# A change to a kernel

A Trainium2 kernel in raw Bass. Each change is traced through the code before it is run; then its result is given, and at the end why.

## The inputs

From the reference program:

~~~python
kernel_name = 'mk_adj_preln_d2_adj_r2_aa3cb6'
~~~

The reference program's inputs, by name, type and shape:

~~~text
x: float32 [128, 128, 128]
adj: float32 [128, 128]
L0_gnn_W1: float32 [128, 128]
L0_gnn_b1: float32 [128]
L0_gnn_W2: float32 [128, 128]
L0_gnn_b2: float32 [128]
L1_gnn_Wg0: float32 [128, 128]
L1_gnn_bg0: float32 [128]
L1_gnn_Wg1: float32 [128, 128]
L1_gnn_bg1: float32 [128]
L1_gnn_Wih: float32 [4, 512, 128]
L1_gnn_Whh: float32 [4, 512, 128]
L1_gnn_bih: float32 [4, 512]
L1_gnn_bhh: float32 [4, 512]
~~~

## The kernel

This version passes the check below. Parts that the changes do not touch are left out, as marked.

~~~python
from contextlib import ExitStack
import concourse.bass as bass
from concourse import mybir
F32 = mybir.dt.float32
ALU = mybir.AluOpType
ACT = mybir.ActivationFunctionType
AX_X = mybir.AxisListType.X
N = 128
F = 16
LEAF = 16
LEVELS = 4
SPLITS = [[64], [32, 96], [16, 48, 80, 112]]
LANES = 2 * LEVELS
QR_SWEEPS = 16
DEFLATE = 8.0 * 2.0 ** -24
QR_EPS2 = (2.0 ** -24) ** 2
TINY = 1e-30
QR_PER = 88
RAYLEIGH_CLIP = 4e-5
REGULAR = 1e-12
REFINES = 2
BATCH, D = 128, 128
GB = 4
STREAMS = 4
ROUNDS = BATCH // (GB * STREAMS)
GW = GB * D
SKIPS = 4
LN_EPS = 1e-5
GATE_I, GATE_F, GATE_G, GATE_O = range(4)
TWIST = N // 2
HALF = GW // 2
CELLS = [(1, 0, 0, N // 2), (1, 0, N // 2, N // 2)] + [(p, j, 0, N // p) for p in range(2, SKIPS + 1) for j in range(p)]
class Tally:
    def __init__(self, sem, base=0):
        self.sem, self.base, self.n = sem, base, 0
    def did(self, ins):
        ins.then_inc(self.sem, 1)
        self.n += 1
        return self.n
    def last(self, eng):
        eng.wait_ge(self.sem, self.base + self.n)
def build(nc, t_in, out):
    with ExitStack() as ctx:
        def sb(name, shape, dt=F32):
            return ctx.enter_context(nc.sbuf_tensor(name, shape, dt))
        def sem(name):
            return ctx.enter_context(nc.semaphore(name))
        banks = [ctx.enter_context(nc.psum_tensor(f"bank{i}", [128, 512], F32)) for i in range(8)]
        adj = sb("adj", [N, N])
        ident = sb("ident", [N, N + 1])
# ... lines 51 to 56 left out
        A = sb("A", [N, N])
# ... lines 58 to 67 left out
        PV = sb("PV", [N, 8 * GW])
        RC = sb("RC", [N, N * LANES])
        BIG = sb("BIG", [N, 8 * GW])
# ... lines 71 to 73 left out
        U = sb("U", [N, N])
        UT = sb("UT", [N, N])
        QT = sb("QT", [N, N])
        cnt = sb("cnt", [N, F])
        XG = sb("XG", [N, F])
# ... lines 79 to 81 left out
        EV = sb("EV", [N, LEVELS, N])
# ... lines 83 to 85 left out
        X = sb("X", [N, BATCH, D])
        stats = sb("stats", [N, BATCH, 6])
        ln = sb("ln", [N, 4, BATCH])
# ... lines 89 to 93 left out
        bias = sb("bias", [N, 4 * SKIPS])
        W1, W2, Wg0, Wg1 = sb("W1", [N, D]), sb("W2", [N, D]), sb("Wg0", [N, D]), sb("Wg1", [N, D])
        b1 = sb("b1", [N, 1])
        b2B, bg0B, bg1B = sb("b2B", [N, D]), sb("bg0B", [N, D]), sb("bg1B", [N, D])
        G0 = sb("G0", [N, N])
        spare = sb("spare", [N, 16 * GW])
        w_nat = spare[:, 0:2 * SKIPS * 4 * D].rearrange("n (c p g h) -> n c p g h", c=2, p=SKIPS, g=4)
        X_CHUNKS = 4
# ... lines 102 to 105 left out
        w_turned = sem("w_turned")
        w_kept = sem("w_kept")
        small_turned = sem("small_turned")
        ln_var = sem("ln_var")
        ln_dev = sem("ln_dev")
        ln_done = sem("ln_done")
        eig_done = sem("eig_done")
        def per_stream(name):
            return [sem(f"{name}{i}") for i in range(STREAMS)]
        h_ready, agg_ready, agg_kept, hid_ready, relu_ready = map(per_stream, ("h", "agg", "aggk", "hid", "relu"))
        out_ready, out_kept, back_ready, x1_ready = map(per_stream, ("o", "ok", "back", "x1"))
        h1_ready, mix_ready, mix_kept, lin_ready, lin_kept = map(per_stream, ("h1", "mix", "mixk", "lin", "link"))
        y_ready, z_ready, z_kept, conv_ready, H_ready = map(per_stream, ("y", "z", "zk", "conv", "H"))
        gates_ready, acts_ready, cell_part, cell_ready = map(per_stream, ("gates", "acts", "cellp", "cell"))
        tanh_ready, hidden_ready, turned_ready, sum_ready = map(per_stream, ("tanh", "hidden", "turned", "sum"))
        bn_done = sem("bn_done")
        PARTS = sum(2 for _, j, _, _ in CELLS if j)
        TURNS = [(c, i) for c in range(len(CELLS)) for i in range(STREAMS)]
# ... lines 124 to 139 left out
        to_pe = sem("to_pe")
        from_pe = sem("from_pe")
# ... lines 142 to 149 left out
        STEPS = N - 1
        def live(k):
            return slice(k + 1, N)
# ... lines 153 to 160 left out
        SIG, T0, R_ = (pick[:, c, 0:1] for c in range(3))
        pieces = [BIG[:, c * GW:(c + 1) * GW] for c in range(8)] + [PV[:, c * GW:(c + 1) * GW] for c in range(8)] \
            + [spare[:, c * GW:(c + 1) * GW] for c in range(16)]
        gI, gF, gG, gO, cS, HS, tS, hS = ([pieces[STREAMS * c + i] for i in range(STREAMS)] for c in range(8))
        hs = [ahead[:, i * GW:(i + 1) * GW] for i in range(STREAMS)]
        gate_out = {GATE_I: gI, GATE_G: gG, GATE_F: gF, GATE_O: gO}
        mixS, linS, yS, zS = gF, gG, gO, cS
        def batches(v):
            return v.rearrange("p (b t) -> p b t", b=GB)
        def nodes(v):
            return v.rearrange("p (n b) -> p n b", b=GB)
        def window(v, p, j, w0, nw):
            first = w0 * p + j
            return nodes(v)[:, first:first + (nw - 1) * p + 1:p, :]
        bank = [[banks[2 * i + c % 2][:] for c in range(4)] for i in range(STREAMS)]
        def gate(i, q, T):
            return banks[2 * i + (q in (GATE_F, GATE_O))][:, HALF * (q in (GATE_G, GATE_O)):][:, 0:T]
        x_dram = t_in["x"].rearrange("b n d -> n b d")
        out_dram = out.rearrange("b n d -> n b d")
        BN_LAG = 16
        @block.sync
        def _(sp):
            sp.dma_start(adj[:], t_in["adj"]).then_inc(adj_in, 16)
            for c in range(X_CHUNKS):
                r = slice(c * BATCH // X_CHUNKS, (c + 1) * BATCH // X_CHUNKS)
                sp.dma_start(X[:, r, :], x_dram[:, r, :]).then_inc(x_in[c], 16)
            for c, name in enumerate(("L1_gnn_Wih", "L1_gnn_Whh")):
                for p in range(SKIPS):
                    sp.dma_start(w_nat[:, c, p], t_in[name][p].rearrange("(g u) h -> u g h", g=4)).then_inc(weights_in, 16)
            for t, name in ((W1, "L0_gnn_W1"), (W2, "L0_gnn_W2"), (Wg0, "L1_gnn_Wg0"), (Wg1, "L1_gnn_Wg1")):
                sp.dma_start(t[:], t_in[name]).then_inc(small_in, 16)
            for t, name in ((b2B, "L0_gnn_b2"), (bg0B, "L1_gnn_bg0"), (bg1B, "L1_gnn_bg1")):
                sp.dma_start(t[:], t_in[name].rearrange("(a d) -> a d", a=1).to_broadcast([N, D])).then_inc(small_in, 16)
            sp.dma_start(b1[:], t_in["L0_gnn_b1"].rearrange("(d a) -> d a", a=1)).then_inc(small_in, 16)
            for c, name in enumerate(("L1_gnn_bih", "L1_gnn_bhh")):
                sp.dma_start(bias_nat[:, c, :], t_in[name].rearrange("p (g u) -> (p g) u", g=4)).then_inc(small_in, 16)
            with nc.sync.Fori(0, ROUNDS) as it:
                for i in range(STREAMS):
                    b = bass.ds(it * (STREAMS * GB) + i * GB, GB)
                    sp.wait_ge(sum_ready[i], it + 1)
                    sp.dma_start(out_dram[:, b, :], X[:, b, :]).then_inc(stored, 16)
            sp.wait_ge(stored, 16 * ROUNDS * STREAMS)
        @block.gpsimd
        def _(pool):
            p = Tally(consts)
            nc.gpsimd.memset(ones[:], 1.0).then_inc(pool_s, 1)
            pool.wait_ge(pool_s, 1)
            p.did(nc.gpsimd.affine_select(out=ident[:, 0:N], in_=ones[:], compare_op=ALU.is_equal, fill=0.0,
                                          base=0, pattern=[[-1, N]], channel_multiplier=1))
# ... lines 210 to 218 left out
            p.did(nc.gpsimd.memset(sg, 1.0))
            pool.wait_ge(consts, 7)
            pool.wait_ge(leaf_ready, 1)
            S = lambda i, n=1: sg[:, i:i + n]
            PAR, NEG1, HALF, P_, OG = 0, 2, 4, 14, 18
            q = Tally(pool_q)
            def op(ins):
                q.did(ins)
                q.last(pool)
# ... lines 228 to 231 left out
            TT = nc.gpsimd.tensor_tensor
            TS = nc.gpsimd.tensor_scalar
            with nc.gpsimd.Fori(0, QR_SWEEPS) as k:
                pool.sem_clear(pool_q)
                q = Tally(pool_q)
                def op(ins):
                    q.did(ins)
                    q.last(pool)
# ... lines 240 to 292 left out
                op(TT(d16[:, LEAF - 1:LEAF], SIG, gam[:, LEAF - 1:LEAF], ALU.add))
                assert q.n == QR_PER, q.n
            nc.gpsimd.tensor_copy(S(PAR), S(PAR)).then_inc(leaf_sign, 1)
        @block.scalar
        def _(act):
            act.wait_ge(rs_in, 1)
            nc.scalar.activation(m[5][:], m[4][:], ACT.Sqrt).then_inc(rs_out, 1)
            for k in range(STEPS):
                act.wait_ge(xb_ready, k + 1)
                nc.scalar.activation(sc[:, 0:1], banks[0][:, N:N + 1], ACT.Sqrt).then_inc(sigma_ready, 1)
                act.wait_ge(sign_ready, k + 1)
                nc.scalar.activation(uB[:, k % 2, live(k)], banks[0][:, live(k)], ACT.Copy).then_inc(row_ready, 1)
                act.wait_ge(u_ready, k + 1)
                nc.scalar.activation(Um[:, k:k + 1], u_c[:], ACT.Copy).then_inc(um_kept, 1)
            for c in range(2 * SKIPS):
                act.wait_ge(w_turned, c + 1)
                nc.scalar.activation(wT[:, c // SKIPS, c % SKIPS, :], banks[c % 2][:], ACT.Copy).then_inc(w_kept, 1)
            act.wait_ge(small_turned, 1)
            nc.scalar.activation(adjT[:], banks[0][:, 0:N], ACT.Copy).then_inc(w_kept, 1)
            nc.scalar.activation(bias[:], banks[0][:, N:N + 4 * SKIPS], ACT.Copy).then_inc(w_kept, 1)
            act.wait_ge(small_turned, 2)
            nc.scalar.activation(G0[:], banks[1][:, 0:N], ACT.Copy).then_inc(w_kept, 1)
            act.wait_ge(ln_var, 1)
            nc.scalar.activation(ln[:, 2, :], ln[:, 1, :], ACT.Sqrt).then_inc(ln_dev, 1)
            act.wait_ge(rs_in, 2)
            nc.scalar.activation(sc[:, 24:28], sc[:, 20:24], ACT.Sqrt).then_inc(rs_out, 1)
            def batch(it, i, b):
                return it * (STREAMS * GB) + (i * GB + b)
            def normalize(it, i, b, done):
                at = bass.ds(batch(it, i, b), 1)
                ins = nc.scalar.activation(hs[i][:, b * D:(b + 1) * D], X[:, at, :].rearrange("p b d -> p (b d)"),
                                           ACT.Relu, bias=ln[:, 3, at], scale=ln[:, 2, at])
                if b == GB - 1:
                    ins.then_inc(done[i], 1)
            def first_layer(it, more):
                for i in range(STREAMS):
                    act.wait_ge(hid_ready[i], it + 1)
                    nc.scalar.activation(linS[i], bank[i][1], ACT.Relu, bias=b1[:, 0:1]).then_inc(relu_ready[i], 1)
                if more:
                    for i in range(STREAMS):
                        for b in range(GB):
                            normalize(it + 1, i, b, h_ready)
            act.wait_ge(ln_done, 1)
            for i in range(STREAMS):
                for b in range(GB):
                    normalize(0, i, b, h_ready)
            with nc.scalar.Fori(0, ROUNDS - 1) as it:
                first_layer(it, True)
            first_layer(ROUNDS - 1, False)
            act.wait_ge(ln_var, 2)
            nc.scalar.activation(ln[:, 2, :], ln[:, 1, :], ACT.Sqrt).then_inc(ln_dev, 1)
            act.wait_ge(ln_done, 2)
            nc.scalar.activation(act_scratch[:], ln[:, 2, 0:1], ACT.Sigmoid).then_inc(tables, 1)
            for i in range(STREAMS):
                for b in range(GB):
                    normalize(0, i, b, h1_ready)
            def gates(it, c, i, qs):
                p, j, _, nw = CELLS[c]
                T = GB * nw
                for q in qs:
                    if q == GATE_F and j == 0:
                        continue
                    at = (p - 1) * 4 + q
                    last = nc.scalar.activation(gate_out[q][i][:, 0:T], gate(i, q, T),
                                                ACT.Tanh if q == GATE_G else ACT.Sigmoid, bias=bias[:, at:at + 1])
                if q == GATE_F:
                    last.then_inc(acts_ready[i], 1)
            def cell_tanh(it, c, i):
                T = GB * CELLS[c][3]
                act.wait_ge(cell_ready[i], it * len(CELLS) + c + 1)
                nc.scalar.activation(tS[i][:, 0:T], cS[i][:, 0:T], ACT.Tanh).then_inc(tanh_ready[i], 1)
            def second_layer(it, more):
                act.wait_ge(tables, it + 1)
                nc.scalar.activation(act_scratch[:], ln[:, 2, 0:1], ACT.Sigmoid).then_inc(tables, 1)
                for i in range(STREAMS):
                    act.wait_ge(lin_kept[i], it + 1)
                    nc.scalar.activation(yS[i], linS[i], ACT.Relu).then_inc(y_ready[i], 1)
                for i in range(STREAMS):
                    act.wait_ge(conv_ready[i], it + 1)
                    nc.scalar.activation(nodes(HS[i]).rearrange("p n b -> p b n"), batches(bank[i][0]),
                                         ACT.Relu).then_inc(H_ready[i], 1)
                todo = [(i, b) for i in range(STREAMS) for b in range(GB)] if more else []
                for n, (c, i) in enumerate(TURNS):
                    act.wait_ge(gates_ready[i], it * len(CELLS) + c + 1)
                    gates(it, c, i, (GATE_I, GATE_G, GATE_F))
                    if n:
                        cell_tanh(it, *TURNS[n - 1])
                    gates(it, c, i, (GATE_O,))
                    if todo and n % 2:
                        normalize(it + 1, *todo.pop(0), h1_ready)
                cell_tanh(it, *TURNS[-1])
            with nc.scalar.Fori(0, ROUNDS - 1) as it:
                second_layer(it, True)
            second_layer(ROUNDS - 1, False)
        B = [b[:, 0:N] for b in banks]
        M = [x[:] for x in m]
        @block.tensor
        def _(pe):
            n = [0]
            def mms(*jobs):
                n[0] += 1
                pe.wait_ge(to_pe, n[0])
                for j in jobs:
                    if len(j) == 2:
                        last = nc.tensor.transpose(j[0], j[1], ident[:, 0:N])
                    else:
                        last = nc.tensor.matmul(j[0], j[1], j[2], start=True, stop=True)
                last.then_inc(from_pe, 1)
            def householder(k):
                pe.wait_ge(x_ready, k + 1)
                nc.tensor.matmul(banks[0][:, k + 1:N + 1], ident[:, N:N + 1].to_broadcast([N, N]),
                                 ident[:, k + 1:N + 1], start=True, stop=True).then_inc(xb_ready, 1)
                pe.wait_ge(u_ready, k + 1)
                pe.wait_ge(a_ready, k + 1)
                nc.tensor.matmul(banks[1][:, live(k)], u_c[:].to_broadcast([N, N]), A[:, live(k)],
                                 start=True, stop=True).then_inc(pb_ready, 1)
                nc.tensor.matmul(banks[2][:, 0:1], A[:], u_c[:], start=True, stop=True).then_inc(p_ready, 1)
            mms((B[3], ones[:], M[0]))
            mms((B[3], M[6]))
# ... lines 412 to 425 left out
            mms((B[3], M[8], M[5]))
            pe.wait_ge(weights_in, 16 * 2 * SKIPS)
            for c in range(2 * SKIPS):
                if c >= 2:
                    pe.wait_ge(w_kept, c - 1)
                for q in range(4):
                    last = nc.tensor.transpose(banks[c % 2][:, q * D:(q + 1) * D], w_nat[:, c // SKIPS, c % SKIPS, q, :],
                                               ident[:, 0:N])
                last.then_inc(w_turned, 1)
            pe.wait_ge(small_in, 16 * 10)
            pe.wait_ge(w_kept, 2 * SKIPS)
            nc.tensor.transpose(banks[0][:, 0:N], adj[:], ident[:, 0:N])
            K = 4 * SKIPS
            nc.tensor.matmul(banks[0][:, N:N + K], bias_nat[:, 0, :], ident[0:K, 0:K], start=True, stop=False)
            nc.tensor.matmul(banks[0][:, N:N + K], bias_nat[:, 1, :], ident[0:K, 0:K],
                             start=False, stop=True).then_inc(small_turned, 1)
            pe.wait_ge(w_kept, 2 * SKIPS + 2)
            nc.tensor.matmul(banks[1][:, 0:N], bg0B[:], adjT[:], start=True, stop=True).then_inc(small_turned, 1)
            for f in range(F):
                pe.wait_ge(stv, f + 1)
                ins = nc.tensor.matmul(banks[6][:, 0:1], BIG[:, f * N:(f + 1) * N], ones[:, 0:1],
                                       start=(f == 0), stop=(f == F - 1))
            ins.then_inc(from_pe, 1)
            mms((B[3], V4[:, 0, :]), (banks[6][:, 0:1], sc[:, 30:31].to_broadcast([N, N]), ones[:, 0:1]))
            mms((B[3], M[1], QT[:]), (B[4], QT[:], M[1]), (banks[5][:, 0:1], QT[:], sc[:, 31:32]))
            for r in range(REFINES):
                mms((B[3], Lap[:], U[:]))
                mms((B[4], U[:], M[0]), (B[5], U[:], U[:]))
                mms((B[6], ones[:], M[5]))
                mms((B[3], UT[:], M[5]), (B[4], M[5], UT[:]))
            mms((banks[3][:, 0:1], U[:], sc[:, 32:33]))
            mms((B[4], UT[:]))
            pe.wait_ge(eig_done, 1)
            with nc.tensor.Fori(0, ROUNDS) as it:
                for i in range(STREAMS):
                    pe.wait_ge(h_ready[i], it + 1)
                    for b in range(GB):
                        last = nc.tensor.matmul(bank[i][0][:, b * N:(b + 1) * N], hs[i][:, b * D:(b + 1) * D], U[:],
                                                start=True, stop=True)
                    last.then_inc(agg_ready[i], 1)
                for i in range(STREAMS):
                    pe.wait_ge(agg_kept[i], it + 1)
                    nc.tensor.matmul(bank[i][1], W1[:], mixS[i], start=True, stop=True).then_inc(hid_ready[i], 1)
                for i in range(STREAMS):
                    pe.wait_ge(relu_ready[i], it + 1)
                    for b in range(GB):
                        last = nc.tensor.matmul(bank[i][2][:, b * D:(b + 1) * D], linS[i][:, b * N:(b + 1) * N], W2[:],
                                                start=True, stop=True)
                    last.then_inc(out_ready[i], 1)
                for i in range(STREAMS):
                    pe.wait_ge(out_kept[i], it + 1)
                    nc.tensor.matmul(bank[i][3], UT[:], zS[i], start=True, stop=True).then_inc(back_ready[i], 1)
            def mix(it, i):
                pe.wait_ge(h1_ready[i], it + 1)
                for b in range(GB):
                    last = nc.tensor.matmul(bank[i][0][:, b * N:(b + 1) * N], hs[i][:, b * D:(b + 1) * D], adjT[:],
                                            start=True, stop=True)
                last.then_inc(mix_ready[i], 1)
            def turn_back(it, i):
                pe.wait_ge(hidden_ready[i], it * len(CELLS) + len(CELLS))
                for b in range(GB):
                    last = nc.tensor.transpose(bank[i][1][:, b * D:(b + 1) * D], nodes(HS[i])[:, :, b],
                                               ident[:, 0:N])
                last.then_inc(turned_ready[i], 1)
            def second_layer(it):
                for i in range(STREAMS):
                    pe.wait_ge(mix_kept[i], it + 1)
                    nc.tensor.matmul(bank[i][2], Wg0[:], mixS[i], start=True, stop=True).then_inc(lin_ready[i], 1)
                for i in range(STREAMS):
                    pe.wait_ge(y_ready[i], it + 1)
                    for b in range(GB):
                        last = nc.tensor.matmul(bank[i][3][:, b * D:(b + 1) * D], yS[i][:, b * N:(b + 1) * N], Wg1[:],
                                                start=True, stop=True)
                    last.then_inc(z_ready[i], 1)
                for i in range(STREAMS):
                    pe.wait_ge(z_kept[i], it + 1)
                    for b in range(GB):
                        last = nc.tensor.matmul(bank[i][0][:, b * N:(b + 1) * N], zS[i][:, b * D:(b + 1) * D], adjT[:],
                                                start=True, stop=True)
                    last.then_inc(conv_ready[i], 1)
                for c, (p, j, w0, nw) in enumerate(CELLS):
                    T = GB * nw
                    for i in range(STREAMS):
                        todo = [q for q in (GATE_I, GATE_G, GATE_F, GATE_O) if j or q != GATE_F]
                        xt = window(HS[i], p, j, w0, nw)
                        if c == 0:
                            pe.wait_ge(H_ready[i], it + 1)
                        elif j == 0:
                            pe.wait_ge(hidden_ready[i], it * len(CELLS) + c)
                        else:
                            pe.wait_ge(tanh_ready[i], it * len(CELLS) + c)
                        early = [q for q in todo if q in (GATE_I, GATE_F)]
                        for q in early:
                            last = nc.tensor.matmul(gate(i, q, T), wT[:, 0, p - 1, q * D:(q + 1) * D], xt,
                                                    start=True, stop=(j == 0))
                        if j:
                            pe.wait_ge(hidden_ready[i], it * len(CELLS) + c)
                            for q in early:
                                last = nc.tensor.matmul(gate(i, q, T), wT[:, 1, p - 1, q * D:(q + 1) * D],
                                                        hS[i][:, 0:T], start=False, stop=True)
                        for q in todo:
                            if q in early:
                                continue
                            last = nc.tensor.matmul(gate(i, q, T), wT[:, 0, p - 1, q * D:(q + 1) * D], xt,
                                                    start=True, stop=(j == 0))
                            if j:
                                last = nc.tensor.matmul(gate(i, q, T), wT[:, 1, p - 1, q * D:(q + 1) * D],
                                                        hS[i][:, 0:T], start=False, stop=True)
                        last.then_inc(gates_ready[i], 1)
# ... lines 535 to 548 left out
        def _(dve):
            t = Tally(v_)
            V = nc.vector
            asked, answered = [0], [0]
            def op(ins):
                t.did(ins)
                t.last(dve)
            def ask(ins):
                ins.then_inc(to_pe, 1)
                asked[0] += 1
                answered[0] += 1
                dve.wait_ge(from_pe, answered[0])
            def S(i, n=1):
                return sc[:, i:i + n]
            def total(dst, a, b, alu=ALU.add, junk=None):
                op(V.tensor_tensor_reduce(out=(m[9][:] if junk is None else junk), in0=a, in1=b, scale=1.0, scalar=0.0,
                                          op0=ALU.mult, op1=alu, accum_out=dst))
            I = ident[:, 0:N]
# ... lines 567 to 597 left out
            h = Tally(hv)
            def step(ins):
                h.did(ins)
                return h.n
            def x_statistics(b):
                if b % (BATCH // X_CHUNKS) == 0:
                    dve.wait_ge(x_in[b // (BATCH // X_CHUNKS)], 16)
                V.bn_stats(stats[:, b, :], X[:, b, :]).then_inc(bn_done, 1)
            def second_update(k, n_first, n_scale):
                dve.wait_ge(hv, max(n_first, n_scale))
                V.scalar_tensor_tensor(out=A[:, live(k)], in0=uB[:, k % 2, live(k)], scalar=S(NHW), in1=A[:, live(k)],
                                       op0=ALU.mult, op1=ALU.add).then_inc(a_ready, 1)
# ... lines 610 to 688 left out
            dve.wait_ge(um_kept, STEPS)
            for b in range(STEPS - BN_LAG, BATCH):
                x_statistics(b)
            dve.wait_ge(bn_done, BATCH)
            def deviations(n):
                st = stats[:].rearrange("p b s -> p s b")
                mean, var, inv, off = (ln[:, c, :] for c in range(4))
                op(V.tensor_tensor(mean, st[:, 1, :], st[:, 4, :], ALU.subtract))
                op(V.tensor_tensor(off, mean, mean, ALU.mult))
                op(V.tensor_tensor(var, st[:, 2, :], st[:, 5, :], ALU.add))
                op(V.scalar_tensor_tensor(out=var, in0=off, scalar=D / 4.0, in1=var, op0=ALU.mult, op1=ALU.add))
                op(V.tensor_tensor(mean, st[:, 1, :], st[:, 4, :], ALU.add))
                V.tensor_scalar(var, var, 1.0 / D, LN_EPS, ALU.mult, ALU.add).then_inc(ln_var, 1)
                dve.wait_ge(ln_var, n)
                dve.wait_ge(ln_dev, n)
                op(V.reciprocal(inv, inv))
                op(V.tensor_tensor(off, inv, inv, ALU.mult))
                op(V.tensor_tensor(off, off, var, ALU.mult))
                op(V.tensor_scalar(off, off, -0.5, 1.5, ALU.mult, ALU.add))
                op(V.tensor_tensor(inv, off, inv, ALU.mult))
                V.scalar_tensor_tensor(out=off, in0=mean, scalar=-0.5, in1=inv, op0=ALU.mult, op1=ALU.mult)\
                    .then_inc(ln_done, 1)
            ask(V.tensor_tensor(M[2], A[:], I, ALU.mult))
            op(V.tensor_copy(dB[:], B[3]))
            op(V.tensor_tensor(M[1], B[4], below[:, 0:N], ALU.mult))
            ask(V.tensor_tensor(M[1], M[1], hB[:], ALU.mult))
            op(V.tensor_copy(M[0], B[3]))
            op(V.tensor_copy(M[8], B[4]))
            ask(V.tensor_tensor(M[6], I, M[0], ALU.add))
            for r in range(6):
                op(V.tensor_copy(M[3], B[3]))
                ask(V.tensor_copy(M[4], B[4]))
                op(V.tensor_tensor(M[6], M[6], B[5], ALU.add))
            ask(V.tensor_tensor(M[7], M[6], hB[:], ALU.mult))
            ask(V.tensor_copy(M[5], B[3]))
            op(V.tensor_tensor(QT[:], I, B[3], ALU.add))
            deviations(1)
            LO, HI, H1, H2, LAM = 18, 19, 33, 34, 35
            op(V.scalar_tensor_tensor(out=M[0], in0=eB[:], scalar=-1.0, in1=eB[:], op0=ALU.mult, op1=ALU.max))
            op(V.tensor_copy(M[1], M[0]))
# ... lines 729 to 766 left out
            for f in range(F):
                V.tensor_scalar(BIG[:, f * N:(f + 1) * N], iota_f[:], cnt[:, f:f + 1], None, ALU.is_ge).then_inc(stv, 1)
            answered[0] += 1
            dve.wait_ge(from_pe, answered[0])
            op(V.tensor_scalar(S(LAM), banks[6][:, 0:1], 1.0, S(H1), ALU.subtract, ALU.mult))
            op(V.tensor_tensor(S(LAM), S(LAM), S(LO), ALU.add))
# ... lines 773 to 855 left out
            CC, ZZ, LF = 44, 47, 50
# ... lines 857 to 908 left out
            dve.wait_ge(w_kept, 2 * SKIPS + 3)
            def group(it, i):
                return bass.ds(it * (STREAMS * GB) + i * GB, GB)
            def statistics(it, i):
                dve.wait_ge(x1_ready[i], it + 1)
                for b in range(GB):
                    at = bass.ds(it * (STREAMS * GB) + (i * GB + b), 1)
                    V.bn_stats(stats[:, at, :].rearrange("p b s -> p (b s)"),
                               X[:, at, :].rearrange("p b d -> p (b d)")).then_inc(bn_done, 1)
            def first_layer(it, before):
                for i in range(STREAMS):
                    dve.wait_ge(agg_ready[i], it + 1)
                    V.tensor_copy(mixS[i], bank[i][0]).then_inc(agg_kept[i], 1)
                if before is not None:
                    statistics(before, 0)
                    statistics(before, 1)
                for i in range(STREAMS):
                    dve.wait_ge(out_ready[i], it + 1)
                    V.tensor_tensor(batches(zS[i]), batches(bank[i][2]), b2B[:].unsqueeze(1).to_broadcast([N, GB, D]),
                                    ALU.add).then_inc(out_kept[i], 1)
                if before is not None:
                    statistics(before, 2)
                    statistics(before, 3)
                for i in range(STREAMS):
                    dve.wait_ge(back_ready[i], it + 1)
                    V.tensor_tensor(X[:, group(it, i), :], X[:, group(it, i), :], batches(bank[i][3]),
                                    ALU.add).then_inc(x1_ready[i], 1)
            first_layer(0, None)
            with V.Fori(1, ROUNDS) as it:
                first_layer(it, it - 1)
            for i in range(STREAMS):
                statistics(ROUNDS - 1, i)
            dve.wait_ge(bn_done, 2 * BATCH)
            deviations(2)
            def cell(it, c, i):
                p, j, _, nw = CELLS[c]
                T = GB * nw
                dve.wait_ge(acts_ready[i], it * len(CELLS) + c + 1)
                if j == 0:
                    V.tensor_tensor(cS[i][:, 0:T], gI[i][:, 0:T], gG[i][:, 0:T], ALU.mult).then_inc(cell_ready[i], 1)
                    return
                parts = it * PARTS + sum(2 for _, jj, _, _ in CELLS[:c] if jj)
                V.tensor_tensor(gI[i][:, 0:T], gI[i][:, 0:T], gG[i][:, 0:T], ALU.mult).then_inc(cell_part[i], 1)
                V.tensor_tensor(gF[i][:, 0:T], gF[i][:, 0:T], cS[i][:, 0:T], ALU.mult).then_inc(cell_part[i], 1)
                dve.wait_ge(cell_part[i], parts + 2)
                V.tensor_tensor(cS[i][:, 0:T], gI[i][:, 0:T], gF[i][:, 0:T], ALU.add).then_inc(cell_ready[i], 1)
            def hidden(it, c, i):
                p, j, w0, nw = CELLS[c]
                T = GB * nw
                dve.wait_ge(tanh_ready[i], it * len(CELLS) + c + 1)
                if j < p - 1:
                    V.tensor_tensor(hS[i][:, 0:T], gO[i][:, 0:T], tS[i][:, 0:T], ALU.mult).then_inc(hidden_ready[i], 1)
                else:
                    V.tensor_tensor(window(HS[i], p, j, w0, nw), nodes(gO[i][:, 0:T]), nodes(tS[i][:, 0:T]),
                                    ALU.mult).then_inc(hidden_ready[i], 1)
            def keep_mix(it, i):
                dve.wait_ge(mix_ready[i], it + 1)
                V.tensor_copy(mixS[i], bank[i][0]).then_inc(mix_kept[i], 1)
            def residual(it, i):
                dve.wait_ge(turned_ready[i], it + 1)
                V.tensor_tensor(X[:, group(it, i), :], X[:, group(it, i), :], batches(bank[i][1]),
                                ALU.add).then_inc(sum_ready[i], 1)
            def second_layer(it):
                for i in range(STREAMS):
                    dve.wait_ge(lin_ready[i], it + 1)
                    V.tensor_tensor(batches(linS[i]), batches(bank[i][2]), G0[:].unsqueeze(1).to_broadcast([N, GB, N]),
                                    ALU.add).then_inc(lin_kept[i], 1)
                for i in range(STREAMS):
                    dve.wait_ge(z_ready[i], it + 1)
                    V.tensor_tensor(batches(zS[i]), batches(bank[i][3]), bg1B[:].unsqueeze(1).to_broadcast([N, GB, D]),
                                    ALU.add).then_inc(z_kept[i], 1)
                for n, turn in enumerate(TURNS):
                    cell(it, *turn)
                    if n:
                        hidden(it, *TURNS[n - 1])
                hidden(it, *TURNS[-1])
            for i in range(STREAMS):
                keep_mix(0, i)
            with V.Fori(0, ROUNDS - 1) as it:
                second_layer(it)
                for i in range(STREAMS):
                    keep_mix(it + 1, i)
                    residual(it, i)
            second_layer(ROUNDS - 1)
            for i in range(STREAMS):
                residual(ROUNDS - 1, i)
_INS = ['x', 'adj', 'L0_gnn_W1', 'L0_gnn_b1', 'L0_gnn_W2', 'L0_gnn_b2', 'L1_gnn_Wg0', 'L1_gnn_bg0', 'L1_gnn_Wg1',
        'L1_gnn_bg1', 'L1_gnn_Wih', 'L1_gnn_Whh', 'L1_gnn_bih', 'L1_gnn_bhh']
_OUTS = [((BATCH, N, D), 'float32')]
def kernel(**inputs):
# ... lines 999 to 1004 left out
    for name in _INS:
        a = _np.ascontiguousarray(inputs[name])
        arrays[f"in_{name}"] = a
        args[name] = nc.dram_tensor(f"in_{name}", a.shape, _mybir.dt.from_np(a.dtype), kind="ExternalInput").ap()
    o = nc.dram_tensor("out_0", _OUTS[0][0], F32, kind="ExternalOutput").ap()
# ... lines 1010 to 1013 left out
~~~

## The check

Each version is built for the chip and then run in the instruction-level simulator with its race detector on. The run must end, and the outputs must be finite and agree with the reference within bounds. A version can fail by a data race, a semaphore race, a deadlock, NaN or inf, wrong values, a read of memory that it has not written, or a refusal by the build. The simulator fills memory that was never written with NaN and refuses most reads of bytes that still belong to an earlier tile.

## Change 1, to the kernel above

~~~diff
--- before.py
+++ after.py
@@ -29,6 +29,9 @@
 GATE_I, GATE_F, GATE_G, GATE_O = range(4)
 TWIST = N // 2
 HALF = GW // 2
+GROUPS = BATCH // GB
+RING = 8
+FIRST = (ROUNDS - 1) * STREAMS * GB
 CELLS = [(1, 0, 0, N // 2), (1, 0, N // 2, N // 2)] + [(p, j, 0, N // p) for p in range(2, SKIPS + 1) for j in range(p)]
 class Tally:
     def __init__(self, sem, base=0):
@@ -106,13 +109,16 @@
         w_turned = sem("w_turned")
         w_kept = sem("w_kept")
         small_turned = sem("small_turned")
+        normed, turned_h, h_kept, first_ready, first_kept = map(sem, ("normed", "turned_h", "h_kept", "first", "firstk"))
+        ring_in = [sem(f"ring_in{c}") for c in range(RING)]
+        last_dev = sem("last_dev")
         ln_var = sem("ln_var")
         ln_dev = sem("ln_dev")
         ln_done = sem("ln_done")
         eig_done = sem("eig_done")
         def per_stream(name):
             return [sem(f"{name}{i}") for i in range(STREAMS)]
-        h_ready, agg_ready, agg_kept, hid_ready, relu_ready = map(per_stream, ("h", "agg", "aggk", "hid", "relu"))
+        hid_ready, relu_ready = map(per_stream, ("hid", "relu"))
         out_ready, out_kept, back_ready, x1_ready = map(per_stream, ("o", "ok", "back", "x1"))
         h1_ready, mix_ready, mix_kept, lin_ready, lin_kept = map(per_stream, ("h1", "mix", "mixk", "lin", "link"))
         y_ready, z_ready, z_kept, conv_ready, H_ready = map(per_stream, ("y", "z", "zk", "conv", "H"))
@@ -165,6 +171,9 @@
         hs = [ahead[:, i * GW:(i + 1) * GW] for i in range(STREAMS)]
         gate_out = {GATE_I: gI, GATE_G: gG, GATE_F: gF, GATE_O: gO}
         mixS, linS, yS, zS = gF, gG, gO, cS
+        z0S = gO
+        hT = [BIG[:, (6 + c) * GW:(7 + c) * GW] for c in range(2)]
+        ring = [spare[:, (8 + c) * GW:(9 + c) * GW] for c in range(RING)]
         def batches(v):
             return v.rearrange("p (b t) -> p b t", b=GB)
         def nodes(v):
@@ -194,6 +203,10 @@
             sp.dma_start(b1[:], t_in["L0_gnn_b1"].rearrange("(d a) -> d a", a=1)).then_inc(small_in, 16)
             for c, name in enumerate(("L1_gnn_bih", "L1_gnn_bhh")):
                 sp.dma_start(bias_nat[:, c, :], t_in[name].rearrange("p (g u) -> (p g) u", g=4)).then_inc(small_in, 16)
+            for g in range(GROUPS):
+                if g >= RING:
+                    sp.wait_ge(x1_ready[g % STREAMS], (g - RING) // STREAMS + 1)
+                sp.dma_start(batches(ring[g % RING]), x_dram[:, g * GB:(g + 1) * GB, :]).then_inc(ring_in[g % RING], 16)
             with nc.sync.Fori(0, ROUNDS) as it:
                 for i in range(STREAMS):
                     b = bass.ds(it * (STREAMS * GB) + i * GB, GB)
@@ -293,6 +306,9 @@
                 op(TT(d16[:, LEAF - 1:LEAF], SIG, gam[:, LEAF - 1:LEAF], ALU.add))
                 assert q.n == QR_PER, q.n
             nc.gpsimd.tensor_copy(S(PAR), S(PAR)).then_inc(leaf_sign, 1)
+            pool.wait_ge(ln_var, 3)
+            nc.gpsimd.tensor_tensor(ln[:, 2, FIRST:BATCH], ln[:, 1, FIRST:BATCH],
+                                    S(HALF).to_broadcast([N, BATCH - FIRST]), ALU.pow).then_inc(last_dev, 1)
         @block.scalar
         def _(act):
             act.wait_ge(rs_in, 1)
@@ -304,6 +320,8 @@
                 nc.scalar.activation(uB[:, k % 2, live(k)], banks[0][:, live(k)], ACT.Copy).then_inc(row_ready, 1)
                 act.wait_ge(u_ready, k + 1)
                 nc.scalar.activation(Um[:, k:k + 1], u_c[:], ACT.Copy).then_inc(um_kept, 1)
+            act.wait_ge(ln_var, 1)
+            nc.scalar.activation(ln[:, 2, :], ln[:, 1, :], ACT.Sqrt).then_inc(ln_dev, 1)
             for c in range(2 * SKIPS):
                 act.wait_ge(w_turned, c + 1)
                 nc.scalar.activation(wT[:, c // SKIPS, c % SKIPS, :], banks[c % 2][:], ACT.Copy).then_inc(w_kept, 1)
@@ -312,8 +330,27 @@
             nc.scalar.activation(bias[:], banks[0][:, N:N + 4 * SKIPS], ACT.Copy).then_inc(w_kept, 1)
             act.wait_ge(small_turned, 2)
             nc.scalar.activation(G0[:], banks[1][:, 0:N], ACT.Copy).then_inc(w_kept, 1)
-            act.wait_ge(ln_var, 1)
-            nc.scalar.activation(ln[:, 2, :], ln[:, 1, :], ACT.Sqrt).then_inc(ln_dev, 1)
+            act.wait_ge(ln_done, 1)
+            def turn_norm(g):
+                for b in range(GB):
+                    at = slice(g * GB + b, g * GB + b + 1)
+                    ins = nc.scalar.activation(hs[g % STREAMS][:, b * D:(b + 1) * D], X[:, g * GB + b, :],
+                                               ACT.Relu, bias=ln[:, 3, at], scale=ln[:, 2, at])
+                ins.then_inc(normed, 1)
+            def turn_keep(g):
+                act.wait_ge(turned_h, g + 1)
+                nc.scalar.activation(hT[g % 2], banks[g % 2][:], ACT.Copy).then_inc(h_kept, 1)
+            def first_keep(g):
+                act.wait_ge(first_ready, g + 1)
+                nc.scalar.activation(X[:, g * GB:(g + 1) * GB, :], batches(banks[4 + g % 2][:]),
+                                     ACT.Copy).then_inc(first_kept, 1)
+            for g in range(GROUPS + 2):
+                if g < GROUPS:
+                    turn_norm(g)
+                if 1 <= g <= GROUPS:
+                    turn_keep(g - 1)
+                if g >= 2:
+                    first_keep(g - 2)
             act.wait_ge(rs_in, 2)
             nc.scalar.activation(sc[:, 24:28], sc[:, 20:24], ACT.Sqrt).then_inc(rs_out, 1)
             def batch(it, i, b):
@@ -324,23 +361,12 @@
                                            ACT.Relu, bias=ln[:, 3, at], scale=ln[:, 2, at])
                 if b == GB - 1:
                     ins.then_inc(done[i], 1)
-            def first_layer(it, more):
+            for it in range(ROUNDS):
                 for i in range(STREAMS):
                     act.wait_ge(hid_ready[i], it + 1)
-                    nc.scalar.activation(linS[i], bank[i][1], ACT.Relu, bias=b1[:, 0:1]).then_inc(relu_ready[i], 1)
-                if more:
-                    for i in range(STREAMS):
-                        for b in range(GB):
-                            normalize(it + 1, i, b, h_ready)
-            act.wait_ge(ln_done, 1)
-            for i in range(STREAMS):
-                for b in range(GB):
-                    normalize(0, i, b, h_ready)
-            with nc.scalar.Fori(0, ROUNDS - 1) as it:
-                first_layer(it, True)
-            first_layer(ROUNDS - 1, False)
+                    nc.scalar.activation(linS[i], bank[i][3 * it % 2], ACT.Relu, bias=b1[:, 0:1]).then_inc(relu_ready[i], 1)
             act.wait_ge(ln_var, 2)
-            nc.scalar.activation(ln[:, 2, :], ln[:, 1, :], ACT.Sqrt).then_inc(ln_dev, 1)
+            nc.scalar.activation(ln[:, 2, 0:FIRST], ln[:, 1, 0:FIRST], ACT.Sqrt).then_inc(ln_dev, 1)
             act.wait_ge(ln_done, 2)
             nc.scalar.activation(act_scratch[:], ln[:, 2, 0:1], ACT.Sigmoid).then_inc(tables, 1)
             for i in range(STREAMS):
@@ -372,6 +398,8 @@
                     nc.scalar.activation(nodes(HS[i]).rearrange("p n b -> p b n"), batches(bank[i][0]),
                                          ACT.Relu).then_inc(H_ready[i], 1)
                 todo = [(i, b) for i in range(STREAMS) for b in range(GB)] if more else []
+                if more:
+                    act.wait_ge(ln_done, 3)
                 for n, (c, i) in enumerate(TURNS):
                     act.wait_ge(gates_ready[i], it * len(CELLS) + c + 1)
                     gates(it, c, i, (GATE_I, GATE_G, GATE_F))
@@ -446,6 +474,28 @@
                 ins = nc.tensor.matmul(banks[6][:, 0:1], BIG[:, f * N:(f + 1) * N], ones[:, 0:1],
                                        start=(f == 0), stop=(f == F - 1))
             ins.then_inc(from_pe, 1)
+            def turn(g):
+                pe.wait_ge(normed, g + 1)
+                if g >= 2:
+                    pe.wait_ge(h_kept, g - 1)
+                for b in range(GB):
+                    last = nc.tensor.transpose(banks[g % 2][:, b * D:(b + 1) * D], hs[g % STREAMS][:, b * D:(b + 1) * D],
+                                               ident[:, 0:N])
+                last.then_inc(turned_h, 1)
+            def first_product(g):
+                pe.wait_ge(h_kept, g + 1)
+                if g >= 2:
+                    pe.wait_ge(first_kept, g - 1)
+                for b in range(GB):
+                    last = nc.tensor.matmul(banks[4 + g % 2][:, b * D:(b + 1) * D], hT[g % 2][:, b * D:(b + 1) * D], W1[:],
+                                            start=True, stop=True)
+                last.then_inc(first_ready, 1)
+            for g in range(GROUPS + 1):
+                if g < GROUPS:
+                    turn(g)
+                if g:
+                    first_product(g - 1)
+            pe.wait_ge(first_kept, GROUPS)
             mms((B[3], V4[:, 0, :]), (banks[6][:, 0:1], sc[:, 30:31].to_broadcast([N, N]), ones[:, 0:1]))
             mms((B[3], M[1], QT[:]), (B[4], QT[:], M[1]), (banks[5][:, 0:1], QT[:], sc[:, 31:32]))
             for r in range(REFINES):
@@ -456,25 +506,24 @@
             mms((banks[3][:, 0:1], U[:], sc[:, 32:33]))
             mms((B[4], UT[:]))
             pe.wait_ge(eig_done, 1)
-            with nc.tensor.Fori(0, ROUNDS) as it:
-                for i in range(STREAMS):
-                    pe.wait_ge(h_ready[i], it + 1)
+            for it in range(ROUNDS):
+                for i in range(STREAMS):
+                    g = it * STREAMS + i
                     for b in range(GB):
-                        last = nc.tensor.matmul(bank[i][0][:, b * N:(b + 1) * N], hs[i][:, b * D:(b + 1) * D], U[:],
+                        last = nc.tensor.matmul(bank[i][3 * it % 2][:, b * N:(b + 1) * N], X[:, g * GB + b, :], U[:],
                                                 start=True, stop=True)
-                    last.then_inc(agg_ready[i], 1)
-                for i in range(STREAMS):
-                    pe.wait_ge(agg_kept[i], it + 1)
-                    nc.tensor.matmul(bank[i][1], W1[:], mixS[i], start=True, stop=True).then_inc(hid_ready[i], 1)
+                    last.then_inc(hid_ready[i], 1)
                 for i in range(STREAMS):
                     pe.wait_ge(relu_ready[i], it + 1)
+                    if it:
+                        pe.wait_ge(x1_ready[i], it)
                     for b in range(GB):
-                        last = nc.tensor.matmul(bank[i][2][:, b * D:(b + 1) * D], linS[i][:, b * N:(b + 1) * N], W2[:],
-                                                start=True, stop=True)
+                        last = nc.tensor.matmul(bank[i][(3 * it + 1) % 2][:, b * D:(b + 1) * D],
+                                                linS[i][:, b * N:(b + 1) * N], W2[:], start=True, stop=True)
                     last.then_inc(out_ready[i], 1)
                 for i in range(STREAMS):
                     pe.wait_ge(out_kept[i], it + 1)
-                    nc.tensor.matmul(bank[i][3], UT[:], zS[i], start=True, stop=True).then_inc(back_ready[i], 1)
+                    nc.tensor.matmul(bank[i][(3 * it + 2) % 2], UT[:], z0S[i], start=True, stop=True).then_inc(back_ready[i], 1)
             def mix(it, i):
                 pe.wait_ge(h1_ready[i], it + 1)
                 for b in range(GB):
@@ -690,17 +739,17 @@
             for b in range(STEPS - BN_LAG, BATCH):
                 x_statistics(b)
             dve.wait_ge(bn_done, BATCH)
-            def deviations(n):
-                st = stats[:].rearrange("p b s -> p s b")
-                mean, var, inv, off = (ln[:, c, :] for c in range(4))
+            def variance(r):
+                st = stats[:].rearrange("p b s -> p s b")[:, :, r]
+                mean, var, off = ln[:, 0, r], ln[:, 1, r], ln[:, 3, r]
                 op(V.tensor_tensor(mean, st[:, 1, :], st[:, 4, :], ALU.subtract))
                 op(V.tensor_tensor(off, mean, mean, ALU.mult))
                 op(V.tensor_tensor(var, st[:, 2, :], st[:, 5, :], ALU.add))
                 op(V.scalar_tensor_tensor(out=var, in0=off, scalar=D / 4.0, in1=var, op0=ALU.mult, op1=ALU.add))
                 op(V.tensor_tensor(mean, st[:, 1, :], st[:, 4, :], ALU.add))
                 V.tensor_scalar(var, var, 1.0 / D, LN_EPS, ALU.mult, ALU.add).then_inc(ln_var, 1)
-                dve.wait_ge(ln_var, n)
-                dve.wait_ge(ln_dev, n)
+            def inverse(r):
+                mean, var, inv, off = (ln[:, c, r] for c in range(4))
                 op(V.reciprocal(inv, inv))
                 op(V.tensor_tensor(off, inv, inv, ALU.mult))
                 op(V.tensor_tensor(off, off, var, ALU.mult))
@@ -708,13 +757,20 @@
                 op(V.tensor_tensor(inv, off, inv, ALU.mult))
                 V.scalar_tensor_tensor(out=off, in0=mean, scalar=-0.5, in1=inv, op0=ALU.mult, op1=ALU.mult)\
                     .then_inc(ln_done, 1)
+            variance(slice(0, BATCH))
             ask(V.tensor_tensor(M[2], A[:], I, ALU.mult))
             op(V.tensor_copy(dB[:], B[3]))
             op(V.tensor_tensor(M[1], B[4], below[:, 0:N], ALU.mult))
             ask(V.tensor_tensor(M[1], M[1], hB[:], ALU.mult))
             op(V.tensor_copy(M[0], B[3]))
             op(V.tensor_copy(M[8], B[4]))
-            ask(V.tensor_tensor(M[6], I, M[0], ALU.add))
+            dve.wait_ge(ln_var, 1)
+            dve.wait_ge(ln_dev, 1)
+            V.tensor_tensor(M[6], I, M[0], ALU.add).then_inc(to_pe, 1)
+            inverse(slice(0, BATCH))
+            answered[0] += 1
+            asked[0] += 1
+            dve.wait_ge(from_pe, answered[0])
             for r in range(6):
                 op(V.tensor_copy(M[3], B[3]))
                 ask(V.tensor_copy(M[4], B[4]))
@@ -722,7 +778,6 @@
             ask(V.tensor_tensor(M[7], M[6], hB[:], ALU.mult))
             ask(V.tensor_copy(M[5], B[3]))
             op(V.tensor_tensor(QT[:], I, B[3], ALU.add))
-            deviations(1)
             LO, HI, H1, H2, LAM = 18, 19, 33, 34, 35
             op(V.scalar_tensor_tensor(out=M[0], in0=eB[:], scalar=-1.0, in1=eB[:], op0=ALU.mult, op1=ALU.max))
             op(V.tensor_copy(M[1], M[0]))
@@ -912,34 +967,31 @@
             def statistics(it, i):
                 dve.wait_ge(x1_ready[i], it + 1)
                 for b in range(GB):
-                    at = bass.ds(it * (STREAMS * GB) + (i * GB + b), 1)
-                    V.bn_stats(stats[:, at, :].rearrange("p b s -> p (b s)"),
-                               X[:, at, :].rearrange("p b d -> p (b d)")).then_inc(bn_done, 1)
-            def first_layer(it, before):
-                for i in range(STREAMS):
-                    dve.wait_ge(agg_ready[i], it + 1)
-                    V.tensor_copy(mixS[i], bank[i][0]).then_inc(agg_kept[i], 1)
-                if before is not None:
-                    statistics(before, 0)
-                    statistics(before, 1)
+                    at = it * (STREAMS * GB) + i * GB + b
+                    V.bn_stats(stats[:, at, :], X[:, at, :]).then_inc(bn_done, 1)
+            for it in range(ROUNDS):
+                if it:
+                    statistics(it - 1, 0)
+                    statistics(it - 1, 1)
                 for i in range(STREAMS):
                     dve.wait_ge(out_ready[i], it + 1)
-                    V.tensor_tensor(batches(zS[i]), batches(bank[i][2]), b2B[:].unsqueeze(1).to_broadcast([N, GB, D]),
-                                    ALU.add).then_inc(out_kept[i], 1)
-                if before is not None:
-                    statistics(before, 2)
-                    statistics(before, 3)
-                for i in range(STREAMS):
+                    V.tensor_tensor(batches(z0S[i]), batches(bank[i][(3 * it + 1) % 2]),
+                                    b2B[:].unsqueeze(1).to_broadcast([N, GB, D]), ALU.add).then_inc(out_kept[i], 1)
+                if it:
+                    statistics(it - 1, 2)
+                    statistics(it - 1, 3)
+                if it == ROUNDS - 1:
+                    dve.wait_ge(bn_done, BATCH + FIRST)
+                    variance(slice(0, FIRST))
+                    dve.wait_ge(ln_var, 2)
+                    dve.wait_ge(ln_dev, 2)
+                    inverse(slice(0, FIRST))
+                for i in range(STREAMS):
+                    g = it * STREAMS + i
                     dve.wait_ge(back_ready[i], it + 1)
-                    V.tensor_tensor(X[:, group(it, i), :], X[:, group(it, i), :], batches(bank[i][3]),
-                                    ALU.add).then_inc(x1_ready[i], 1)
-            first_layer(0, None)
-            with V.Fori(1, ROUNDS) as it:
-                first_layer(it, it - 1)
-            for i in range(STREAMS):
-                statistics(ROUNDS - 1, i)
-            dve.wait_ge(bn_done, 2 * BATCH)
-            deviations(2)
+                    dve.wait_ge(ring_in[g % RING], 16 * (g // RING + 1))
+                    V.tensor_tensor(X[:, g * GB:(g + 1) * GB, :], batches(ring[g % RING]),
+                                    batches(bank[i][(3 * it + 2) % 2]), ALU.add).then_inc(x1_ready[i], 1)
             def cell(it, c, i):
                 p, j, _, nw = CELLS[c]
                 T = GB * nw
@@ -984,6 +1036,12 @@
                 hidden(it, *TURNS[-1])
             for i in range(STREAMS):
                 keep_mix(0, i)
+                statistics(ROUNDS - 1, i)
+            dve.wait_ge(bn_done, 2 * BATCH)
+            variance(slice(FIRST, BATCH))
+            dve.wait_ge(ln_var, 3)
+            dve.wait_ge(last_dev, 1)
+            inverse(slice(FIRST, BATCH))
             with V.Fori(0, ROUNDS - 1) as it:
                 second_layer(it)
                 for i in range(STREAMS):
~~~

### Trace

1. The diff in order.
   - Constants GROUPS=32, RING=8, FIRST=7*4*4=112.
   - Semaphores: 14 new, with h/agg/aggk (12) dropped.
   - Views: `z0S` = gO, `hT` = BIG pieces 6 and 7, `ring` = spare pieces 8..15.
   - SP: 32 ring loads before the store loop.
   - Pool: a `pow` on ln[:, 2, 112:128].
   - ACT: the first Sqrt moves up. A norm/keep/keep loop over 32 groups is added. The layer-0 relu is unrolled, and the second Sqrt covers 0:112. `ln_done` 3 is awaited.
   - PE: transposes into banks 0/1 and products with W1 into banks 4/5, after the `stv` loop. Layer 0 is unrolled with alternating banks.
   - DVE: `deviations` is split into `variance` and `inverse`, layer 0 is unrolled, and the last 16 batches' statistics are postponed.

2. Views. BIG is pieces 0..7, PV 8..15, spare 16..31. So gI=BIG 0-3, gF=BIG 4-7, gG=PV 0-3, gO=PV 4-7, cS=spare 0-3, HS=spare 4-7, tS=spare 8-11, hS=spare 12-15. `w_nat` fills 2*4*4*128=4096 columns, spare 0-7, so the ring starts exactly after it. The ring covers tS and hS, which are written only in the second layer. DVE has by then waited x1_ready 8 in `statistics(ROUNDS - 1, i)`, so all ring reads are complete before any `cell_ready`. `hT` is above the printed `stv` use of BIG (16*128=2048 columns, pieces 0-3). Uses of BIG, spare and `sg` in the left-out sturm and twisted lines cannot be checked.

3. Ring. Group 8: `sp.wait_ge(x1_ready[g % STREAMS], (g - RING) // STREAMS + 1)` waits x1_ready[0]>=1, the read of group 0, same slot. Group 31 waits x1_ready[3]>=6, round 5, group 23. DVE waits `16 * (g // RING + 1)`: 16 for group 0, 64 for group 31. Each slot has its own semaphore, and its next load follows the previous consumption, so no two in-flight loads share one; this meets the Trainium skill's DMA page rule on semaphores per slot.

4. Early Sqrt and ln_done. DVE increments `ln_var` to 1 before its first `ask`. ACT waits it right after the Householder steps, before any `w_turned`, so ACT needs nothing from PE there. DVE later waits ln_dev 1 with no PE job outstanding. `inverse` reads var and mean, covered by `op` waits and `dve.wait_ge(ln_var, 1)`. The M[6] job increments to_pe once and from_pe is waited once, so the counts still match.

5. Does the group loop deadlock? ACT runs norm0; norm1, keep0; norm2, keep1, first0; and so on. PE runs turn0; turn1, fp0; turn2, fp1. keep0 needs turn0; fp0 needs h_kept 1; first0 needs fp0; turn2 needs normed 3 and h_kept 1, both issued before first0. At the tail, fp31 needs h_kept 32 and ACT iteration 33 keeps it. PE enters after 16 `stv`, and ACT reaches `rs_in` 2 after the loop. Whether DVE needs `rs_out` 2 before `stv` is in omitted lines; V4, which the four roots appear to belong to, is used by PE only after the group loop.

6. Buffer reuse in that loop. hT[g%2] is rewritten by keep(g) after first_keep(g-2), which waited first_ready g-1, so product g-2 has read it. Bank g%2 is rewritten by turn(g) after h_kept>=g-1. Bank 4+g%2 follows first_kept>=g-1. hs[g%4] is rewritten at norm(g); ACT has by then waited turned_h g-1, so turn(g-4) is over. Bank 1 also held G0: PE's turn(1) waits normed 2, from ACT instructions after the G0 copy, and the TensorE page of the Trainium skill states ACT is strict FIFO. Bank 0's old reads are closed by `pe.wait_ge(w_kept, 2 * SKIPS + 2)`. Bank 4 reads by DVE precede `stv`. Then `pe.wait_ge(first_kept, GROUPS)` precedes later jobs on banks 3-6.

7. Values. hT is h transposed, [d, node]; the product with W1 is [node, d'], kept in X. Layer 0 computes X.T @ U, which equals W1.T(h.T U). The b1 bias still sits on partition d'. The original x comes back from the ring at the residual add, so overwriting X loses nothing. bn_stats reads of the old X ended at bn_done 128.

8. Layer 0 banks. it=0: agg bank 0, out 1, back 0. it=1: agg 1, out 0, back 1. it=7: agg 1, out 0, back 1.
   - agg(1) on bank 1 follows out_kept round 0, waited before back.
   - out(1) on bank 0 needs back(0) read, closed by `pe.wait_ge(x1_ready[i], it)`.
   - back(it) reuses the agg bank after relu_ready.
   - After round 7, mix on the even bank follows out_kept 8. z on the odd bank follows DVE's x1 through mix_kept and lin_kept.
   - linS is rewritten after hid_ready, posted behind the out matmuls; PE matmuls complete in program order. z0S is rewritten after back_ready of the round before.

9. Removed waits. The agg and h pairs went with mixS in layer 0; no printed line still names them. X as PE operand is covered by first_kept 32, eig_done remains, and DVE overwrites X group g only after back_ready, behind the agg reads.

10. Statistics. At it=7, rounds 0..6 give bn_done 128+112=240, exactly BATCH+FIRST. ln_var becomes 2. ACT has no unmet dependency, since all relu work preceded out_ready 8, and it returns ln_dev 2. x1 of round 7 follows; PE has issued back already because all out_kept came first. Round 0 normalization reads ln columns 0..15 while DVE later writes columns 112..127, disjoint.

11. Last part. After keep_mix, bn_done reaches 256 and variance(112:128) gives ln_var 3. Pool computes row 2 from row 1, DVE waits last_dev 1, and inverse gives ln_done 3. ACT waits 3 inside second_layer, before its first normalize(it+1). DVE needs only Pool here, so no cycle appears. The operands are SBUF, legal for Pool. In Pool's scope HALF is the local 4, so S(HALF) is sg column 4; its value 0.5 and partition count are set in omitted lines.

12. Instructions and space. No SBUF tensor is added and the semaphore count grows by two. Matmul outputs stay within one 512-column bank per instruction. ACT evacuates PSUM; Pool never touches it.

13. Weighing: every printed reuse has a closing wait. The riskiest new access is hT together with X rewritten during the eigen solve, closed by h_kept/first_kept and the ring; the residue is the unseen use of BIG, spare and sg. The forecast is a pass.

Verdict before the run: it passes the check (chance of passing: 77 in 100).

### Result

The version passed the check. It also gave the right result on a Trainium2 chip.

## Why change 1 passed

A near version deadlocked:

~~~text
DeadlockException: Deadlock detected!
simulate(): machine quiescent with 65 timeline(s) still parked — deadlock:
  core 0 I-10734: parked on SemWait { wait: SyncWait { sync_type: semaphore, id: 125, ant_name: Some("ln_dev"), wait_mode: sem_ge_imm, wait_value: Some(1), wait_reg: None }, receive_overhead_ns: 7 }
  core 0 I-1172: parked on SemWait { wait: SyncWait { sync_type: semaphore, id: 107, ant_name: Some("w_turned"), wait_mode: sem_ge_imm, wait_value: Some(1), wait_reg: None }, receive_overhead_ns: 8 }
[cut]
~~~

From that version to this one:

~~~diff
--- before.py
+++ after.py
@@ -321,4 +321,6 @@
                 act.wait_ge(u_ready, k + 1)
                 nc.scalar.activation(Um[:, k:k + 1], u_c[:], ACT.Copy).then_inc(um_kept, 1)
+            act.wait_ge(ln_var, 1)
+            nc.scalar.activation(ln[:, 2, :], ln[:, 1, :], ACT.Sqrt).then_inc(ln_dev, 1)
             for c in range(2 * SKIPS):
                 act.wait_ge(w_turned, c + 1)
@@ -329,6 +331,4 @@
             act.wait_ge(small_turned, 2)
             nc.scalar.activation(G0[:], banks[1][:, 0:N], ACT.Copy).then_inc(w_kept, 1)
-            act.wait_ge(ln_var, 1)
-            nc.scalar.activation(ln[:, 2, :], ln[:, 1, :], ACT.Sqrt).then_inc(ln_dev, 1)
             act.wait_ge(ln_done, 1)
             def turn_norm(g):
~~~

The place most easily broken is the first Sqrt. DVE now waits `dve.wait_ge(ln_dev, 1)` before `V.tensor_tensor(M[6], I, M[0], ALU.add).then_inc(to_pe, 1)`. PE serves that job, and the rest up to `mms((B[3], M[8], M[5]))`, before its first weight transpose can post `w_turned`. So ACT must post `ln_dev` without needing `w_turned`. Here it does: `act.wait_ge(ln_var, 1)` and the Sqrt stand ahead of the `w_turned` loop, and DVE's `variance(slice(0, BATCH))` posts `ln_var` before asking M[2].

The near version had the Sqrt after the G0 copy. Its message shows one wait parked on `ln_dev` at 1 (I-10734) and one on `w_turned` at 1 (I-1172). In the printed code only DVE and only ACT wait on these. The third leg, PE parked on `to_pe`, is likely; the message is cut there. The cycle is DVE on ACT, ACT on PE, PE on DVE.

The kernel before the change also had the late Sqrt, but called `deviations(1)` after the last of these asks, so PE could reach the weights. The rule comes from the code's program order on each engine; the message confirms it.

The trace in hindsight. The forecast was right, and step 4 decided it: "before any `w_turned`, so ACT needs nothing from PE there". The same step's "before its first `ask`" is likely false: PE has earlier jobs, such as `mms((B[3], ones[:], M[0]))`, so it is the M[2] ask that `variance` precedes. Step 5 says "ACT iteration 33 keeps it", which holds only if iterations are counted from one; `turn_keep(31)` runs at g = 32, and g = 33 runs only `first_keep(31)`. Steps 2, 5 and 11 left doubts on omitted lines: use of BIG, spare and `sg`, `rs_out` before `stv`, and the value of `S(HALF)`. The simulator pass settles these for the simulator; the chip's right result shows no harm in the run made.

To carry over. When a change moves a wait on another engine ahead of a request to a third, check in that other engine's program order that its increment stands before any wait the third engine satisfies only after that request.
